# A change to a kernel

A Trainium2 kernel in raw Bass. Each change is traced through the code before it is run; then its result is given, and at the end why.

## The inputs

From the reference program:

~~~python
kernel_name = 'mk_conv_preact_d1_conv_nchw256_r4_664ca6'
_drawn_inputs = setup_inputs
def setup_inputs(seed: int=0):
    np.random.seed(seed)
    _w = jnp.asarray
    def _rec_inputs():
        import jax
        import jax.numpy as jnp
        _gk = jax.random.key(seed)
        x = -0.0003929 + 0.9999 * jax.random.normal(jax.random.fold_in(_gk, 1), (16, 64, 16, 16), jnp.float32)
        return x
    x = _rec_inputs()
    def _L0_conv_setup():
        import jax, jax.numpy as jnp
        import numpy as np
        HEADS = 8
        DIM_HEAD = 16
        DIM = 64
        HIDDEN = HEADS * DIM_HEAD
        EPS = 1e-05
        def group_norm(x, w, b, groups, eps=EPS):
            B, C, H, W = x.shape
            xg = x.reshape(B, groups, C // groups, H, W)
            mu = xg.mean(axis=(2, 3, 4), keepdims=True)
            var = xg.var(axis=(2, 3, 4), keepdims=True)
            xg = (xg - mu) * jax.lax.rsqrt(var + eps)
            x = xg.reshape(B, C, H, W)
            return x * w[None, :, None, None] + b[None, :, None, None]
        key = jax.random.key(seed)
        ks = jax.random.split(key, 4)
        B, H, W = (16, 16, 16)
        x = jax.random.normal(ks[0], (B, DIM, H, W), dtype=jnp.float32)
        qkv_w = jax.random.normal(ks[1], (3 * HIDDEN, DIM), dtype=jnp.float32) * 0.02
        qkv_b = jnp.zeros((3 * HIDDEN,), dtype=jnp.float32)
        out_w = jax.random.normal(ks[2], (DIM, HIDDEN), dtype=jnp.float32) * 0.02
        out_b = jnp.zeros((DIM,), dtype=jnp.float32)
        gn1_w = jnp.ones((DIM,), dtype=jnp.float32)
        gn1_b = jnp.zeros((DIM,), dtype=jnp.float32)
        gn2_w = jnp.ones((DIM,), dtype=jnp.float32)
        gn2_b = jnp.zeros((DIM,), dtype=jnp.float32)
        return {'x': x, 'gn1_w': gn1_w, 'gn1_b': gn1_b, 'qkv_w': qkv_w, 'qkv_b': qkv_b, 'out_w': out_w, 'out_b': out_b, 'gn2_w': gn2_w, 'gn2_b': gn2_b}
    _L0_conv_all = _L0_conv_setup()
    _L0_conv_in = {k: v for k, v in _L0_conv_all.items() if k in ('gn1_w', 'gn1_b', 'qkv_w', 'qkv_b', 'out_w', 'out_b', 'gn2_w', 'gn2_b')}
    del _L0_conv_all
    return {'x': x, 'L0_conv_gn1_w': _L0_conv_in['gn1_w'], 'L0_conv_gn1_b': _L0_conv_in['gn1_b'], 'L0_conv_qkv_w': _L0_conv_in['qkv_w'], 'L0_conv_qkv_b': _L0_conv_in['qkv_b'], 'L0_conv_out_w': _L0_conv_in['out_w'], 'L0_conv_out_b': _L0_conv_in['out_b'], 'L0_conv_gn2_w': _L0_conv_in['gn2_w'], 'L0_conv_gn2_b': _L0_conv_in['gn2_b']}
def setup_inputs(seed=0):
    import zlib
    import numpy as np
    out = dict(_drawn_inputs(seed))
    spreads = {'L0_conv_gn1_w': (1.0, 0.6),
     'L0_conv_gn1_b': (0.0, 0.507),
     'L0_conv_qkv_b': (0.0, 0.1),
     'L0_conv_out_b': (0.0, 0.1),
     'L0_conv_gn2_w': (1.0, 0.2),
     'L0_conv_gn2_b': (0.0, 0.1)}
    factors = {'L0_conv_qkv_w': 3.233}
    for name, (base, spread) in spreads.items():
        noise = np.random.default_rng([zlib.crc32(name.encode()), seed]).standard_normal(out[name].shape)
        drawn = base * np.exp(spread * noise) if base else spread * noise
        out[name] = jnp.asarray(drawn.astype(out[name].dtype))
    for name, factor in factors.items():
        out[name] = (out[name] * factor).astype(out[name].dtype)
    return out
~~~

## The kernel

This version passes the check below. Parts that the changes do not touch are left out, as marked.

~~~python
import numpy as np
import concourse.bass as bass
import concourse.mybir as mybir
from contextlib import ExitStack
F32 = mybir.dt.float32
F32R = mybir.dt.float32r
ALU = mybir.AluOpType
ACT = mybir.ActivationFunctionType
AX = mybir.AxisListType
IMAGES, CHANNELS, SIDE = 16, 64, 16
PIX = SIDE * SIDE
HEADS, DIM = 8, 16
HIDDEN = HEADS * DIM
PAIRS = IMAGES // 2
P = 2 * CHANNELS
CHUNKS = PIX // 128
BLOCKS = 2 * CHUNKS
GROUPS = 32
# ... lines 19 to 33 stand in the diff
        def sb(name, shape, dt=F32):
            return ctx.enter_context(nc.sbuf_tensor(name, shape, dt))
        def sem(name):
            return ctx.enter_context(nc.semaphore(name))
        def bank(name, shape):
            return ctx.enter_context(nc.psum_tensor(name, shape, F32))
# ... lines 40 to 46 stand in the diff
        bhigh = sb("bhigh", [P, 3 * HIDDEN], F32R)
        bsplit = sb("bsplit", [P, 3 * HIDDEN], F32R)
        ones = sb("ones", [P, 512], F32R)
        scales = sb("scales", [P, 512], F32R)
        xstat = sb("xstat", [P, PAIRS, 6])
        xmv = sb("xmv", [P, PAIRS, 2])
# ... lines 53 to 61 stand in the diff
        coef_p = sb("coef_p", [P, PAIRS])
        mean_r = sb("mean_r", [P, PAIRS])
        rest0 = sb("rest0", [P, PAIRS])
        xn = sb("xn", [P, 2, PIX])
        kmx = sb("kmx", [128, BLOCKS * HEADS])
        ek = sb("ek", [128, 2, BLOCKS * HIDDEN])
        tree = sb("tree", [128, BLOCKS * HEADS, 8])
        tree2 = sb("tree2", [128, BLOCKS * HEADS, 4])
        tree3 = sb("tree3", [128, BLOCKS * HEADS, 2])
        ks = sb("ks", [128, 2, BLOCKS * HEADS])
        rks = sb("rks", [128, BLOCKS * HEADS])
        vs = sb("vs", [128, 2, BLOCKS * HIDDEN])
        nqmax = sb("nqmax", [HIDDEN, 2, 2])
# ... lines 75 to 81 stand in the diff
        oc = sb("oc", [P, 2, PIX])
        osq = sb("osq", [P, PIX])
        ssq = sb("ssq", [P, 2])
        ve = sb("ve", [P, 2])
        orstd = sb("orstd", [P, 2])
        coef_o = sb("coef_o", [P, 2])
        skip = sb("skip", [P, PAIRS, PIX])
        res = sb("res", [P, PAIRS, PIX])
# ... lines 90 to 106 stand in the diff
        tree_step = sem("tree_step")
        ksum_ready, rks_ready, vs_ready = sem("ksum_ready"), sem("rks_ready"), sem("vs_ready")
        qmax_ready, qexp_ready, rq_ready = sem("qmax_ready"), sem("qexp_ready"), sem("rq_ready")
        ctx_done, ctxm_ready, fold_done, fold_ready = (
            sem("ctx_done"), sem("ctxm_ready"), sem("fold_done"), sem("fold_ready"))
        out_done, nb_ready = sem("out_done"), sem("nb_ready")
        ssq_ready, oc_ready, var_done = sem("ssq_ready"), sem("oc_ready"), sem("var_done")
        ve_ready, gn2_ready, coef_o_ready = sem("ve_ready"), sem("gn2_ready"), sem("coef_o_ready")
        skip_ready, res_ready = sem("skip_ready"), sem("res_ready")
        stored = sem("stored")
        def rows(image):
            return slice(image * CHANNELS, (image + 1) * CHANNELS)
# ... lines 119 to 125 stand in the diff
            if value > 0:
                eng.wait_ge(semaphore, value)
        def group_of(p):
            return next(g for g, (a, b) in enumerate(GROUPED) if p < b)
        def of(tensor, p):
            return tensor[:, p:p + 1]
        block = ctx.enter_context(nc.Block())
        @block.sync
        def _(sp):
            x_pair = x.rearrange("(p b) c n -> p (b c) n", b=2)
            o_pair = out.rearrange("(p b) c n -> p (b c) n", b=2)
            for n, (a, b) in enumerate(GROUPED):
                sp.dma_start(x_sb[:, a:b, :], x_pair[a:b].rearrange("p c n -> c p n")).then_inc(x_in[n], DMA)
            for p in range(PAIRS):
                sp.wait_ge(res_ready, p + 1)
                sp.dma_start(o_pair[p], res[:, p, :]).then_inc(stored, DMA)
# ... lines 142 to 158 stand in the diff
                r = p % 2
                pool.wait_ge(kexp_ready, p + 1)
                wait(pool, tree_step, 3 * p)
                e = ek[:, r, :].rearrange("p (g d) -> p g d", d=DIM)
                nc.gpsimd.tensor_tensor(tree[:], e[:, :, 0:8], e[:, :, 8:16], ALU.add).then_inc(tree_step, 1)
                pool.wait_ge(tree_step, 3 * p + 1)
                nc.gpsimd.tensor_tensor(tree2[:], tree[:, :, 0:4], tree[:, :, 4:8],
                                        ALU.add).then_inc(tree_step, 1)
                pool.wait_ge(tree_step, 3 * p + 2)
                wait(pool, ksum_ready, p)
                nc.gpsimd.tensor_tensor(tree3[:], tree2[:, :, 0:2], tree2[:, :, 2:4],
                                        ALU.add).then_inc(tree_step, 1)
                pool.wait_ge(tree_step, 3 * p + 3)
                wait(pool, rks_ready, p - 1)
                nc.gpsimd.tensor_tensor(ks[:, r, :], tree3[:, :, 0], tree3[:, :, 1],
                                        ALU.add).then_inc(ksum_ready, 1)
            def gn2_scale(p):
                if not there(p):
                    return
                r = p % 2
                pool.wait_ge(ve_ready, p + 1)
                wait(pool, coef_o_ready, p - 1)
                nc.gpsimd.tensor_tensor(orstd[:, r:r + 1], ve[:, r:r + 1], minus_half[:, 0:1],
                                        ALU.pow).then_inc(gn2_ready, 1)
# ... lines 183 to 203 stand in the diff
        def _(act):
            act.dma_start(par_avg[:], params).then_inc(par_in, DMA)
            act.dma_start(w_all[:, 0:3 * HIDDEN + CHANNELS], weights).then_inc(w_in, DMA)
            act.wait_ge(b_zero, 1)
            act.dma_start(brow[0:97:32, :], b_qkv).then_inc(b_in, DMA)
            act.dma_start(mats[:], matrices).then_inc(mats_in, DMA)
            act.preload_act_table(ACT.Exp)
            def bias_high():
# ... lines 212 to 225 stand in the diff
                r = p % 2
                act.wait_ge(ksub_ready, p + 1)
                nc.scalar.activation(ek[:, r, :], ek[:, r, :], ACT.Exp).then_inc(kexp_ready, 1)
            def query_exp(p):
                if not there(p):
                    return
                r = p % 2
                act.wait_ge(qmax_ready, p + 1)
                wait(act, out_done, p - 1)
                wait(act, rq_ready, p - 1)
                for image in range(2):
                    last = nc.scalar.activation(eq[:, r, image, :], q_ps[:, image, 0, :], ACT.Exp,
                                                bias=nqmax[:, r, image:image + 1],
                                                accum_out=qs[:, r, image:image + 1])
                last.then_inc(qexp_ready, 1)
            def fold_copy(p):
# ... lines 242 to 248 stand in the diff
                    last = nc.scalar.activation(fold[:, r, image, :], o_ps[r][:, folded(image)],
                                                ACT.Copy, scale=rq[:, r, image:image + 1])
                last.then_inc(fold_ready, 1)
            def squares(p):
                if not there(p):
# ... lines 254 to 257 left out
                wait(act, var_done, p - 1)
                nc.scalar.activation(osq[:], o_ps[r][:, 0:PIX], ACT.Square, bias=of(nb, r),
                                     accum_out=of(ssq, r)).then_inc(ssq_ready, 1)
            def centred(p):
                if not there(p):
                    return
                r = p % 2
# ... lines 265 to 282 stand in the diff
            fold_copy(PAIRS - 1)
            squares(PAIRS - 1)
            centred(PAIRS - 1)
        @block.tensor
        def _(pe):
            def warm_up(count, to):
                for n in range(count):
                    nc.tensor.matmul(to, ones[:, 0:128], ones[:], start=True, stop=True,
                                     skip_group_check=True)
# ... lines 292 to 311 stand in the diff
                                               xn[rows(image), r, chunk * 128:(chunk + 1) * 128],
                                               w_f[rows(image), KV], start=False, stop=(chunk == CHUNKS - 1),
                                               skip_group_check=True)
                        if chunk == CHUNKS - 1:
                            ins.then_inc(kv_done[image], 1)
            def queries(p):
                if not there(p):
# ... lines 319 to 324 stand in the diff
                for image in range(2):
                    nc.tensor.matmul(q_ps[:, image, 0, :], w_f[rows(image), Q], xn[rows(image), r, :],
                                     start=False, stop=True, skip_group_check=True).then_inc(q_done[image], 1)
            def context(p):
                if not there(p):
# ... lines 330 to 351 stand in the diff
                r = p % 2
                pe.wait_ge(fold_ready, p + 1)
                for image in range(2):
                    nc.tensor.matmul(o_ps[r][rows(image), MEAN:MEAN + 1],
                                           qs[:, r, image:image + 1].broadcast_to([HIDDEN, CHANNELS]),
                                           fold[:, r, image, CHANNELS:FOLDS], start=True, stop=True,
                                           skip_group_check=True)
            def outputs(p):
                if not there(p):
                    return
                r = p % 2
                pe.wait_ge(fold_ready, p + 1)
                pe.wait_ge(qexp_ready, p + 1)
                for image in range(2):
                    ins = nc.tensor.matmul(o_ps[r][rows(image), 0:PIX], fold[:, r, image, 0:CHANNELS],
                                           eq[:, r, image, :], start=True, stop=True, skip_group_check=True)
                ins.then_inc(out_done, 1)
            def variance(p):
                if not there(p):
                    return
# ... lines 372 to 466 stand in the diff
            def sum_output_weights():
                nc.vector.tensor_reduce(wo_sb[:, CHANNELS:FOLDS], wo_sb[:, 0:CHANNELS], AX.X,
                                        ALU.add).then_inc(wsum_step, 1)
            def mean_output_weights():
                dve.wait_ge(wsum_step, 1)
                nc.vector.tensor_scalar(wo_sb[:, CHANNELS:FOLDS], wo_sb[:, CHANNELS:FOLDS], 1.0 / IMAGE_SIZE,
                                        None, ALU.mult).then_inc(wsum_ready, 1)
            def prepare_bias():
                dve.wait_ge(bhigh_ready, 1)
                nc.vector.scalar_tensor_tensor(out=bsplit[:], in0=bhigh[:].bitcast(F32),
                                               scalar=par[:, LOW_ROW:LOW_ROW + 1], in1=brow[:],
                                               op0=ALU.mult, op1=ALU.add).then_inc(b_ready, 1)
# ... lines 479 to 485 left out
            def key_max(p):
                if not there(p):
                    return
                for image in range(2):
                    dve.wait_ge(kv_done[image], p + 1)
                wait(dve, ksub_ready, p)
                nc.vector.tensor_reduce(kmx[:], half_of(p, 0), AX.X, ALU.max).then_inc(kmax_ready, 1)
            def key_shift(p):
                if not there(p):
# ... lines 495 to 501 stand in the diff
                if not there(p):
                    return
                for image in range(2):
                    dve.wait_ge(q_done[image], p + 1)
                wait(dve, qexp_ready, p - 1)
                nc.vector.tensor_reduce(nqmax[:, p % 2, :], q_ps[:, :, 0, :], AX.X, ALU.max,
                                        negate=True).then_inc(qmax_ready, 1)
            def key_norm(p):
# ... lines 510 to 512 left out
                wait(dve, vs_ready, p)
                nc.vector.reciprocal(rks[:], ks[:, p % 2, :]).then_inc(rks_ready, 1)
            def last_key_sums():
# ... lines 516 to 518 left out
                nc.vector.tensor_reduce(ks[:, p % 2, :], ek[:, p % 2, :].rearrange("p (g d) -> p g d", d=DIM),
                                        AX.X, ALU.add).then_inc(ksum_ready, 1)
            def scale_values(p):
                if not there(p):
# ... lines 523 to 529 stand in the diff
                if not there(p):
                    return
                r = p % 2
# ... lines 533 to 546 stand in the diff
                r = p % 2
                wait(dve, obc_ready, 1)
                dve.wait_ge(out_done, p + 1)
                wait(dve, oc_ready, p - 1)
                nc.vector.tensor_tensor(of(nb, r), obc[:], o_ps[r][:, MEAN:MEAN + 1],
                                        ALU.subtract).then_inc(nb_ready, 1)
            def variance_eps(p):
                if not there(p):
                    return
                r = p % 2
                dve.wait_ge(var_done, p + 1)
                wait(dve, gn2_ready, p - 1)
                nc.vector.tensor_scalar(of(ve, r), o_ps[r][:, VAR:VAR + 1], 1.0 / PIX, EPS, ALU.mult,
                                        ALU.add).then_inc(ve_ready, 1)
            def output_scale(p):
                if not there(p):
                    return
                r = p % 2
                dve.wait_ge(gn2_ready, p + 1)
                nc.vector.tensor_scalar(of(coef_o, r), of(orstd, r), par[:, GN2_W:GN2_W + 1], None,
                                        ALU.mult).then_inc(coef_o_ready, 1)
            def finish(p):
                if not there(p):
                    return
                r = p % 2
                dve.wait_ge(coef_o_ready, p + 1)
                dve.wait_ge(oc_ready, p + 1)
                dve.wait_ge(skip_ready, p + 1)
                nc.vector.scalar_tensor_tensor(out=res[:, p, :], in0=oc[:, r, :], scalar=of(coef_o, r),
                                               in1=skip[:, p, :], op0=ALU.mult,
                                               op1=ALU.add).then_inc(res_ready, 1)
# ... lines 578 to 628 stand in the diff
            output_scale(PAIRS - 2)
            finish(PAIRS - 2)
            variance_eps(PAIRS - 1)
            output_scale(PAIRS - 1)
            finish(PAIRS - 1)
def kernel(**inputs):
    import concourse.bacc as bacc
    from concourse.bass_utils import run_bass_kernel_spmd
    arr = {k: np.ascontiguousarray(v) for k, v in inputs.items()}
    c = np.arange(P)
    names = ("gn1_w", "gn1_b", "out_b", "gn2_w", "gn2_b")
    low_row = np.where(c % 64 < 32, 0.0, -1.0).astype(np.float32)
# ... lines 641 to 648 stand in the diff
        "weights": np.concatenate([np.concatenate([arr["L0_conv_qkv_w"].T] * 2), arr["L0_conv_out_w"].T], axis=1),
        "b_qkv": np.stack([arr["L0_conv_qkv_b"]] * 4),
        "matrices": matrices,
# ... lines 652 to 659 left out
~~~

## The check

Each version is built for the chip and then run in the instruction-level simulator with its race detector on. The run must end, and the outputs must be finite and agree with the reference within bounds. A version can fail by a data race, a semaphore race, a deadlock, NaN or inf, wrong values, a read of memory that it has not written, or a refusal by the build. The simulator fills memory that was never written with NaN and refuses most reads of bytes that still belong to an earlier tile.

## Change 1, to the kernel above

~~~diff
--- before.py
+++ after.py
@@ -19,15 +19,18 @@
 GROUP_CH = CHANNELS // GROUPS
 EPS = 1e-5
 QSCALE = DIM ** -0.5
-GROUPED = ((0, 1), (1, 3), (3, 5), (5, 8))
-GN_STEPS = 6
+GROUPED = ((0, 1), (1, 2), (2, 4), (4, 8))
 DMA = 16
 GN1_W, GN1_B, OUT_B, GN2_W, GN2_B, LOW_ROW, PARAMS = range(7)
-CENTER, AVG_IMAGE, HEAD_MASK, MATRICES = range(4)
+TILE = 64
+TILES = HIDDEN // TILE
+CENTER, AVG_IMAGE, MATRICES = slice(0, P), slice(P, 2 * P), 2 * P + TILE
+HEAD_MASK = slice(2 * P, 2 * P + TILE)
 Q, KV = slice(0, HIDDEN), slice(HIDDEN, 3 * HIDDEN)
 FOLDS = CHANNELS + 1
 IMAGE_SIZE = CHANNELS * PIX
-WARM = (5, 6, 2, 2, 4)
+EARLY = 2
+WARM = (7, 3, 2, 3)
 def attention_kernel(nc, x, params, weights, b_qkv, matrices, out):
     ctx = ExitStack()
     with ctx:
@@ -40,7 +43,7 @@
         x_sb = sb("x_sb", [P, PAIRS, PIX])
         par_avg = sb("par_avg", [P, PARAMS + P])
         par, avg_group = par_avg[:, 0:PARAMS], par_avg[:, PARAMS:PARAMS + P]
-        mats = sb("mats", [P, MATRICES, P])
+        mats = sb("mats", [P, MATRICES])
         w_all = sb("w_all", [P, 3 * HIDDEN + FOLDS])
         w_f, wo_sb = w_all[:, 0:3 * HIDDEN], w_all[:, 3 * HIDDEN:]
         brow = sb("brow", [P, 3 * HIDDEN])
@@ -53,9 +56,11 @@
         dev = sb("dev", [P, PAIRS])
         dev2 = sb("dev2", [P, PAIRS])
         gvar = sb("gvar", [P, PAIRS])
-        pow_in = sb("pow_in", [P, PAIRS, 2])
-        rstd = sb("rstd", [P, PAIRS, 2])
-        minus_half = sb("minus_half", [P, 2 * PAIRS])
+        minus_mean_x = sb("minus_mean_x", [P, PAIRS])
+        scaled_mean = sb("scaled_mean", [P, PAIRS])
+        pow_in = sb("pow_in", [P, 2, PAIRS])
+        rstd = sb("rstd", [P, 2, PAIRS])
+        minus_half = sb("minus_half", [P, PAIRS])
         coef_a = sb("coef_a", [P, PAIRS])
         mean_a = sb("mean_a", [P, PAIRS])
         coef_b = sb("coef_b", [P, PAIRS])
@@ -75,7 +80,7 @@
         eq = sb("eq", [HIDDEN, 2, 2, PIX])
         qs = sb("qs", [HIDDEN, 2, 2])
         rq = sb("rq", [HIDDEN, 2, 2])
-        ctxm = sb("ctxm", [HIDDEN, 2, HIDDEN])
+        ctxm = sb("ctxm", [HIDDEN, 2, TILE])
         fold = sb("fold", [HIDDEN, 2, 2, FOLDS])
         obc = sb("obc", [P, 1])
         nb = sb("nb", [P, 2])
@@ -90,17 +95,22 @@
         kv_ps = [bank(f"kv_ps{u}", [128, 2, CHUNKS, 2, HEADS, DIM]) for u in range(2)]
         q_ps = bank("q_ps", [128, 2, 2, PIX])
         o_ps = [bank(f"o_ps{u}", [128, 512]) for u in range(2)]
-        MEAN, VAR = PIX, PIX + 1
+        MEAN, VAR = PIX + 2 * TILE, PIX + 2 * TILE + 1
+        AVG, OBC = 512 - 2 * PAIRS, 512 - 2 * PAIRS - 1
         gavg_banks = (o_ps[0], o_ps[1]) * 2
         x_in = [sem(f"x_in{n}") for n in range(len(GROUPED))]
         par_in, mats_in, w_in, b_in = (sem(n) for n in ("par_in", "mats_in", "w_in", "b_in"))
-        b_zero, ones_ready = sem("b_zero"), sem("ones_ready")
+        b_zero, ones_ready, scales_ready = sem("b_zero"), sem("ones_ready"), sem("scales_ready")
         w_ready, bhigh_ready, b_ready = sem("w_ready"), sem("bhigh_ready"), sem("b_ready")
         wsum_step, wsum_ready = sem("wsum_step"), sem("wsum_ready")
-        obc_done, obc_ready = sem("obc_done"), sem("obc_ready")
+        obc_ready = sem("obc_ready")
         xstat_ready, xmv_ready, gavg_done = sem("xstat_ready"), sem("xmv_ready"), sem("gavg_done")
-        gn_step, pow_ready, rstd_ready = sem("gn_step"), sem("pow_ready"), sem("rstd_ready")
-        coef_ready, xn_ready = sem("coef_ready"), sem("xn_ready")
+        dev_ready, dev2_ready, gvar_ready = sem("dev_ready"), sem("dev2_ready"), sem("gvar_ready")
+        mean_x_ready, scaled_ready = sem("mean_x_ready"), sem("scaled_ready")
+        pow_ready, rstd_ready, mean_a_ready = sem("pow_ready"), sem("rstd_ready"), sem("mean_a_ready")
+        pow0_ready, rstd0_ready, mean_r_ready = sem("pow0_ready"), sem("rstd0_ready"), sem("mean_r_ready")
+        coef_ready, rest_ready = sem("coef_ready"), sem("rest_ready")
+        xn_ready = [sem(f"xn_ready{u}") for u in range(2)]
         kv_done = [sem(f"kv_done{n}") for n in range(2)]
         q_done = [sem(f"q_done{n}") for n in range(2)]
         kmax_ready, ksub_ready, kexp_ready = sem("kmax_ready"), sem("ksub_ready"), sem("kexp_ready")
@@ -119,7 +129,7 @@
         def folded(image):
             return slice(image * FOLDS, (image + 1) * FOLDS)
         def context_of(r):
-            return o_ps[r][:, PIX:PIX + 2 * HIDDEN].rearrange("p (i d) -> p i d", i=2)
+            return o_ps[r][:, PIX:PIX + 2 * TILE].rearrange("p (i d) -> p i d", i=2)
         def there(p):
             return 0 <= p < PAIRS
         def wait(eng, semaphore, value):
@@ -142,17 +152,17 @@
             sp.wait_ge(stored, DMA * PAIRS)
         @block.gpsimd
         def _(pool):
-            nc.gpsimd.memset(brow[:], 0.0).then_inc(b_zero, 1)
             nc.gpsimd.memset(minus_half[:], -0.5)
-            nc.gpsimd.memset(ones[:].bitcast(F32), 1.0).then_inc(ones_ready, 1)
-            nc.gpsimd.memset(scales[:].bitcast(F32), QSCALE).then_inc(ones_ready, 1)
+            nc.gpsimd.memset(scales[:].bitcast(F32), QSCALE).then_inc(scales_ready, 1)
             def group_rstd(g):
                 a, b = GROUPED[g]
                 pool.wait_ge(pow_ready, g + 1)
-                nc.gpsimd.tensor_tensor(
-                    rstd[:, a:b, :], pow_in[:, a:b, :],
-                    minus_half[:, 2 * a:2 * b].rearrange("p (a t) -> p a t", t=2),
-                    ALU.pow).then_inc(rstd_ready, 1)
+                nc.gpsimd.tensor_tensor(rstd[:, 1, a:b], pow_in[:, 1, a:b], minus_half[:, a:b],
+                                        ALU.pow).then_inc(rstd_ready, 1)
+            def residual_rstd():
+                pool.wait_ge(pow0_ready, 1)
+                nc.gpsimd.tensor_tensor(rstd[:, 0, :], pow_in[:, 0, :], minus_half[:],
+                                        ALU.pow).then_inc(rstd0_ready, 1)
             def key_sums(p):
                 if not 0 <= p < PAIRS - 1:
                     return
@@ -183,21 +193,26 @@
             def residual(p):
                 if not there(p):
                     return
-                pool.wait_ge(coef_ready, group_of(p) + 1)
+                pool.wait_ge(rest_ready, 1)
                 nc.gpsimd.tensor_scalar(skip[:, p, :], x_sb[:, p, :], of(coef_p, p), of(rest0, p),
                                         ALU.mult, ALU.add).then_inc(skip_ready, 1)
             pool.wait_ge(par_in, DMA)
             group_rstd(0)
             group_rstd(1)
+            key_sums(0)
             group_rstd(2)
-            key_sums(0)
+            key_sums(1)
             group_rstd(3)
-            for i in range(1, PAIRS):
-                residual(i - 1)
+            residual_rstd()
+            key_sums(2)
+            for i in range(3, PAIRS):
+                residual(i - 3)
                 gn2_scale(i - 3)
                 key_sums(i)
+            residual(PAIRS - 3)
+            gn2_scale(PAIRS - 3)
+            residual(PAIRS - 2)
             residual(PAIRS - 1)
-            gn2_scale(PAIRS - 3)
             gn2_scale(PAIRS - 2)
             gn2_scale(PAIRS - 1)
         @block.scalar
@@ -212,14 +227,14 @@
                 act.wait_ge(b_in, DMA)
                 nc.scalar.activation(bhigh[:], brow[:], ACT.Copy).then_inc(bhigh_ready, 1)
             def affine(p):
-                if not there(p):
+                if not EARLY <= p < PAIRS:
                     return
                 act.wait_ge(coef_ready, group_of(p) + 1)
                 for image in range(2):
                     wait(act, kv_done[image], p - 1)
                     wait(act, q_done[image], p - 1)
                 nc.scalar.activation(xn[:, p % 2, :], x_sb[:, p, :], ACT.Identity, bias=of(coef_b, p),
-                                     scale=of(coef_a, p)).then_inc(xn_ready, 1)
+                                     scale=of(coef_a, p)).then_inc(xn_ready[p % 2], 1)
             def key_exp(p):
                 if not there(p):
                     return
@@ -242,7 +257,7 @@
                 if not there(p):
                     return
                 r = p % 2
-                act.wait_ge(fold_done, p + 1)
+                act.wait_ge(fold_done, 2 * TILES * (p + 1))
                 act.wait_ge(rq_ready, p + 1)
                 wait(act, out_done, p - 1)
                 for image in range(2):
@@ -265,18 +280,16 @@
                 wait(act, res_ready, p - 1)
                 nc.scalar.activation(oc[:, r, :], o_ps[r][:, 0:PIX], ACT.Identity,
                                      bias=of(nb, r)).then_inc(oc_ready, 1)
-            affine(0)
             bias_high()
-            affine(1)
             key_exp(0)
             query_exp(0)
             for i in range(1, PAIRS):
                 affine(i + 1)
+                fold_copy(i - 2)
                 key_exp(i)
-                fold_copy(i - 2)
-                query_exp(i)
                 squares(i - 2)
                 centred(i - 2)
+                query_exp(i)
             fold_copy(PAIRS - 2)
             squares(PAIRS - 2)
             centred(PAIRS - 2)
@@ -292,20 +305,36 @@
             def group_average(g):
                 a, b = GROUPED[g]
                 pe.wait_ge(xmv_ready, g + 1)
-                wait(pe, coef_ready, g - 1)
-                nc.tensor.matmul(gavg_banks[g][:, 0:2 * (b - a)], avg_group,
-                                 xmv[:, a:b, :], start=True, stop=True).then_inc(gavg_done, 1)
-            def keys_values(p):
-                if not there(p):
-                    return
-                r = p % 2
-                pe.wait_ge(xn_ready, p + 1)
+                wait(pe, pow_ready, g - 1)
+                ins = nc.tensor.matmul(gavg_banks[g][:, AVG:AVG + 2 * (b - a)], avg_group,
+                                       xmv[:, a:b, :], start=True, stop=True, skip_group_check=True)
+                if g == 2:
+                    pe.wait_ge(mats_in, DMA)
+                    ins = nc.tensor.matmul(gavg_banks[g][:, OBC:OBC + 1], mats[:, CENTER],
+                                           par[:, OUT_B:OUT_B + 1], start=True, stop=True,
+                                           skip_group_check=True)
+                ins.then_inc(gavg_done, 1)
+            def first_bias():
+                pe.wait_ge(b_in, DMA)
+                for image in range(2):
+                    one = slice(image * CHANNELS, image * CHANNELS + 32)
+                    nc.tensor.matmul(kv_ps[0][:, image, :, :, :, :], ones[one, 0:128].bitcast(F32),
+                                     brow[one, KV].unsqueeze(1).broadcast_to([32, CHUNKS, 2 * HIDDEN]),
+                                     start=True, stop=False, skip_group_check=True)
+            def bias(p):
+                r = p % 2
                 wait(pe, vs_ready, p - 1)
+                pe.wait_ge(b_ready, 1)
                 for image in range(2):
                     nc.tensor.matmul(kv_ps[r][:, image, :, :, :, :], ones[rows(image), 0:128],
                                      bsplit[rows(image), KV].unsqueeze(1).broadcast_to(
                                          [CHANNELS, CHUNKS, 2 * HIDDEN]),
                                      start=True, stop=False, skip_group_check=True)
+            def keys_values(p):
+                if not there(p):
+                    return
+                r = p % 2
+                pe.wait_ge(xn_ready[r], p // 2 + 1)
                 for chunk in range(CHUNKS):
                     for image in range(2):
                         ins = nc.tensor.matmul(kv_ps[r][:, image, chunk, :, :, :],
@@ -319,6 +348,9 @@
                     return
                 r = p % 2
                 wait(pe, qexp_ready, p)
+                pe.wait_ge(b_ready, 1)
+                pe.wait_ge(w_ready, 1)
+                pe.wait_ge(scales_ready, 1)
                 for image in range(2):
                     nc.tensor.matmul(q_ps[:, image, 0, :], bsplit[rows(image), Q], scales[rows(image), 0:PIX],
                                      start=True, stop=False, skip_group_check=True)
@@ -330,22 +362,32 @@
                     return
                 r = p % 2
                 pe.wait_ge(vs_ready, p + 1)
-                wait(pe, oc_ready, p - 1)
-                wait(pe, coef_ready, p + 3 if p < 2 else 0)
-                for blk in range(BLOCKS):
-                    image, chunk = divmod(blk, CHUNKS)
-                    cols = slice(blk * HIDDEN, (blk + 1) * HIDDEN)
-                    ins = nc.tensor.matmul(context_of(r)[:, image, :], vs[:, r, cols], ek[:, r, cols],
-                                           start=(blk == 0), stop=(chunk == CHUNKS - 1), skip_group_check=True)
-                ins.then_inc(ctx_done, 1)
+                wait(pe, ve_ready, p - 1)
+                if p < 2:
+                    pe.wait_ge(pow_ready, p + 3)
+                    pe.wait_ge(obc_ready, 1)
+                for image in range(2):
+                    for chunk in range(CHUNKS):
+                        for t in range(TILES):
+                            part = slice(t * TILE, (t + 1) * TILE)
+                            blk = (image * CHUNKS + chunk) * HIDDEN
+                            cols = slice(blk + t * TILE, blk + (t + 1) * TILE)
+                            ins = nc.tensor.matmul(context_of(r)[part, image, :], vs[:, r, cols], ek[:, r, cols],
+                                                   start=(image == 0 and chunk == 0), stop=(chunk == CHUNKS - 1),
+                                                   skip_group_check=True)
+                            if image == 1 and chunk == CHUNKS - 1:
+                                ins.then_inc(ctx_done, 1)
             def folds(p):
                 if not there(p):
                     return
                 pe.wait_ge(ctxm_ready, p + 1)
-                for image in range(2):
-                    ins = nc.tensor.matmul(o_ps[p % 2][:, folded(image)], ctxm[:, image, :], wo_sb,
-                                           start=(image == 0), stop=True, skip_group_check=True)
-                ins.then_inc(fold_done, 1)
+                wait(pe, wsum_ready, 1)
+                for image in range(2):
+                    for t in range(TILES):
+                        part = slice(t * TILE, (t + 1) * TILE)
+                        nc.tensor.matmul(o_ps[p % 2][part, folded(image)], ctxm[part, image, :], wo_sb[part, :],
+                                         start=(image == 0), stop=True,
+                                         skip_group_check=True).then_inc(fold_done, 1)
             def means(p):
                 if not there(p):
                     return
@@ -372,95 +414,100 @@
                 r = p % 2
                 pe.wait_ge(ssq_ready, p + 1)
                 pe.wait_ge(oc_ready, p + 1)
-                nc.tensor.matmul(o_ps[r][:, VAR:VAR + 1], mats[:, AVG_IMAGE, :], of(ssq, r),
+                nc.tensor.matmul(o_ps[r][:, VAR:VAR + 1], mats[:, AVG_IMAGE], of(ssq, r),
                                  start=True, stop=True, skip_group_check=True).then_inc(var_done, 1)
             early = kv_ps[1][:, 0, :, :, :, :]
-            pe.wait_ge(ones_ready, 2)
+            pe.wait_ge(ones_ready, 1)
             warm_up(WARM[0], early)
             pe.wait_ge(par_in, DMA)
             group_average(0)
+            first_bias()
             warm_up(WARM[1], early)
             group_average(1)
-            pe.wait_ge(w_ready, 1)
-            pe.wait_ge(b_ready, 1)
+            pe.wait_ge(w_in, DMA)
             keys_values(0)
             queries(0)
+            warm_up(WARM[2], early)
+            bias(1)
+            keys_values(1)
+            warm_up(WARM[3], o_ps[1][:])
             group_average(2)
-            warm_up(WARM[2], early)
-            keys_values(1)
-            group_average(3)
-            pe.wait_ge(mats_in, DMA)
-            pe.wait_ge(coef_ready, 3)
-            nc.tensor.matmul(o_ps[0][:, 0:1], mats[:, CENTER, :], par[:, OUT_B:OUT_B + 1],
-                             start=True, stop=True).then_inc(obc_done, 1)
-            pe.wait_ge(obc_ready, 1)
-            warm_up(WARM[4], o_ps[0][:])
-            pe.wait_ge(wsum_ready, 1)
-            for i in range(1, PAIRS):
-                queries(i)
+            for i in range(1, PAIRS + 1):
+                if i < PAIRS:
+                    queries(i)
+                if i == 2:
+                    group_average(3)
                 folds(i - 2)
                 means(i - 2)
                 outputs(i - 2)
-                keys_values(i + 1)
+                if i + 1 < PAIRS:
+                    bias(i + 1)
+                    keys_values(i + 1)
+                variance(i - 2)
                 context(i - 1)
-                variance(i - 2)
-            folds(PAIRS - 2)
-            means(PAIRS - 2)
-            outputs(PAIRS - 2)
-            context(PAIRS - 1)
-            variance(PAIRS - 2)
             folds(PAIRS - 1)
             means(PAIRS - 1)
             outputs(PAIRS - 1)
             variance(PAIRS - 1)
         @block.vector
         def _(dve):
-            def raw_stats(g):
-                a, b = GROUPED[g]
-                dve.wait_ge(x_in[g], DMA)
-                for p in range(a, b):
-                    nc.vector.bn_stats(xstat[:, p, :], x_sb[:, p, :]).then_inc(xstat_ready, 1)
+            nc.vector.memset(ones[:].bitcast(F32), 1.0).then_inc(ones_ready, 1)
+            nc.vector.memset(brow[:], 0.0).then_inc(b_zero, 1)
+            def raw_stats(p):
+                dve.wait_ge(x_in[group_of(p)], DMA)
+                nc.vector.bn_stats(xstat[:, p, :], x_sb[:, p, :]).then_inc(xstat_ready, 1)
             def channel_moments(g):
                 a, b = GROUPED[g]
                 for p in range(a, b):
                     dve.wait_ge(xstat_ready, p + 1)
                     ins = nc.vector.bn_aggr(xmv[:, p, :], xstat[:, p, :])
                 ins.then_inc(xmv_ready, 1)
-            def averages_of(g):
-                a, b = GROUPED[g]
-                return gavg_banks[g][:, 0:2 * (b - a)].rearrange("p (a t) -> p a t", t=2)
             def group_variance(g):
                 a, b = GROUPED[g]
-                avg, s = averages_of(g), GN_STEPS * g
+                avg = gavg_banks[g][:, AVG:AVG + 2 * (b - a)].rearrange("p (a t) -> p a t", t=2)
                 dve.wait_ge(gavg_done, g + 1)
                 nc.vector.tensor_tensor(dev[:, a:b], xmv[:, a:b, 0], avg[:, :, 0],
-                                        ALU.subtract).then_inc(gn_step, 1)
-                dve.wait_ge(gn_step, s + 1)
-                nc.vector.tensor_tensor(dev2[:, a:b], dev[:, a:b], dev[:, a:b], ALU.mult).then_inc(gn_step, 1)
-                dve.wait_ge(gn_step, s + 2)
-                nc.vector.tensor_tensor(gvar[:, a:b], dev2[:, a:b], avg[:, :, 1], ALU.add).then_inc(gn_step, 1)
-                dve.wait_ge(gn_step, s + 3)
-                nc.vector.tensor_scalar(pow_in[:, a:b, 0], gvar[:, a:b], EPS, None, ALU.add)
-                nc.vector.tensor_scalar(pow_in[:, a:b, 1], gvar[:, a:b], 1.0 + EPS, EPS * EPS,
+                                        ALU.subtract).then_inc(dev_ready, 1)
+                nc.vector.tensor_scalar(minus_mean_x[:, a:b], avg[:, :, 0], -1.0, None,
+                                        ALU.mult).then_inc(mean_x_ready, 1)
+                dve.wait_ge(dev_ready, g + 1)
+                nc.vector.tensor_tensor(dev2[:, a:b], dev[:, a:b], dev[:, a:b],
+                                        ALU.mult).then_inc(dev2_ready, 1)
+                dve.wait_ge(mean_x_ready, g + 1)
+                dve.wait_ge(par_in, DMA)
+                nc.vector.tensor_scalar(scaled_mean[:, a:b], minus_mean_x[:, a:b], par[:, GN1_W:GN1_W + 1],
+                                        None, ALU.mult).then_inc(scaled_ready, 1)
+                dve.wait_ge(dev2_ready, g + 1)
+                nc.vector.tensor_tensor(gvar[:, a:b], dev2[:, a:b], avg[:, :, 1],
+                                        ALU.add).then_inc(gvar_ready, 1)
+                dve.wait_ge(gvar_ready, g + 1)
+                nc.vector.tensor_scalar(pow_in[:, 1, a:b], gvar[:, a:b], 1.0 + EPS, EPS * EPS,
                                         ALU.mult, ALU.add).then_inc(pow_ready, 1)
             def group_coefficients(g):
                 a, b = GROUPED[g]
-                avg, s = averages_of(g), GN_STEPS * g
                 dve.wait_ge(rstd_ready, g + 1)
-                dve.wait_ge(par_in, DMA)
-                nc.vector.tensor_scalar(coef_a[:, a:b], rstd[:, a:b, 1], par[:, GN1_W:GN1_W + 1], None,
-                                        ALU.mult).then_inc(gn_step, 1)
-                nc.vector.tensor_scalar(coef_p[:, a:b], rstd[:, a:b, 0], 1.0, None, ALU.add)
-                nc.vector.tensor_tensor(mean_r[:, a:b], rstd[:, a:b, 0], avg[:, :, 0],
-                                        ALU.mult).then_inc(gn_step, 1)
-                dve.wait_ge(gn_step, s + 5)
-                nc.vector.tensor_tensor(mean_a[:, a:b], coef_a[:, a:b], avg[:, :, 0],
-                                        ALU.mult).then_inc(gn_step, 1)
-                nc.vector.tensor_scalar(rest0[:, a:b], mean_r[:, a:b], -1.0, par[:, GN2_B:GN2_B + 1],
-                                        ALU.mult, ALU.add)
-                dve.wait_ge(gn_step, s + 6)
-                nc.vector.tensor_scalar(coef_b[:, a:b], mean_a[:, a:b], -1.0, par[:, GN1_B:GN1_B + 1],
-                                        ALU.mult, ALU.add).then_inc(coef_ready, 1)
+                dve.wait_ge(scaled_ready, g + 1)
+                nc.vector.tensor_tensor(mean_a[:, a:b], rstd[:, 1, a:b], scaled_mean[:, a:b],
+                                        ALU.mult).then_inc(mean_a_ready, 1)
+                nc.vector.tensor_scalar(coef_a[:, a:b], rstd[:, 1, a:b], par[:, GN1_W:GN1_W + 1], None,
+                                        ALU.mult)
+                dve.wait_ge(mean_a_ready, g + 1)
+                nc.vector.tensor_scalar(coef_b[:, a:b], mean_a[:, a:b], par[:, GN1_B:GN1_B + 1], None,
+                                        ALU.add).then_inc(coef_ready, 1)
+            def residual_variance():
+                nc.vector.tensor_scalar(pow_in[:, 0, :], gvar[:], EPS, None, ALU.add).then_inc(pow0_ready, 1)
+            def residual_coefficients():
+                dve.wait_ge(rstd0_ready, 1)
+                nc.vector.tensor_tensor(mean_r[:], rstd[:, 0, :], minus_mean_x[:],
+                                        ALU.mult).then_inc(mean_r_ready, 1)
+                nc.vector.tensor_scalar(coef_p[:], rstd[:, 0, :], 1.0, None, ALU.add)
+                dve.wait_ge(mean_r_ready, 1)
+                nc.vector.tensor_scalar(rest0[:], mean_r[:], par[:, GN2_B:GN2_B + 1], None,
+                                        ALU.add).then_inc(rest_ready, 1)
+            def affine(p):
+                dve.wait_ge(coef_ready, group_of(p) + 1)
+                nc.vector.tensor_scalar(xn[:, p, :], x_sb[:, p, :], of(coef_a, p), of(coef_b, p), ALU.mult,
+                                        ALU.add).then_inc(xn_ready[p], 1)
             def prepare_weights():
                 dve.wait_ge(w_in, DMA)
                 nc.vector.tensor_scalar(w_f[:, Q], w_f[:, Q], QSCALE, None, ALU.mult).then_inc(w_ready, 1)
@@ -495,7 +542,7 @@
                     return
                 r = p % 2
                 dve.wait_ge(kmax_ready, p + 1)
-                wait(dve, ctx_done, p - 1)
+                wait(dve, ctx_done, TILES * (p - 1))
                 nc.vector.tensor_tensor(per_head(ek[:, r, :]), half_of(p, 0), spread(kmx[:]),
                                         ALU.subtract).then_inc(ksub_ready, 1)
             def query_max(p):
@@ -523,7 +570,7 @@
                     return
                 r = p % 2
                 dve.wait_ge(rks_ready, p + 1)
-                wait(dve, ctx_done, p - 1)
+                wait(dve, ctx_done, TILES * (p - 1))
                 nc.vector.tensor_tensor(per_head(vs[:, r, :]), half_of(p, 1), spread(rks[:]),
                                         ALU.mult).then_inc(vs_ready, 1)
             def mask_context(p):
@@ -533,14 +580,14 @@
                 dve.wait_ge(qexp_ready, p + 1)
                 wait(dve, fold_ready, p - 1)
                 nc.vector.reciprocal(rq[:, r, :], qs[:, r, :]).then_inc(rq_ready, 1)
-                dve.wait_ge(ctx_done, p + 1)
-                wait(dve, fold_done, p)
+                dve.wait_ge(ctx_done, TILES * (p + 1))
+                wait(dve, fold_done, 2 * TILES * p)
                 nc.vector.tensor_tensor(ctxm[:], context_of(r),
-                                        mats[:, HEAD_MASK, :].unsqueeze(1).broadcast_to([P, 2, HIDDEN]),
+                                        mats[:, HEAD_MASK].unsqueeze(1).broadcast_to([P, 2, TILE]),
                                         ALU.mult).then_inc(ctxm_ready, 1)
             def output_bias():
-                dve.wait_ge(obc_done, 1)
-                nc.vector.tensor_copy(obc[:], o_ps[0][:, 0:1]).then_inc(obc_ready, 1)
+                dve.wait_ge(gavg_done, 3)
+                nc.vector.tensor_copy(obc[:], gavg_banks[2][:, OBC:OBC + 1]).then_inc(obc_ready, 1)
             def minus_mean(p):
                 if not there(p):
                     return
@@ -578,51 +625,63 @@
             raw_stats(0)
             channel_moments(0)
             group_variance(0)
-            prepare_weights()
             raw_stats(1)
             channel_moments(1)
             group_coefficients(0)
+            affine(0)
             group_variance(1)
-            sum_output_weights()
+            prepare_weights()
             prepare_bias()
-            mean_output_weights()
+            key_max(0)
             group_coefficients(1)
-            raw_stats(2)
-            channel_moments(2)
-            key_max(0)
-            group_variance(2)
+            affine(1)
             key_shift(0)
             query_max(0)
-            group_coefficients(2)
+            raw_stats(2)
             raw_stats(3)
-            channel_moments(3)
+            channel_moments(2)
             key_max(1)
+            group_variance(2)
             output_bias()
             key_shift(1)
             key_norm(0)
-            group_variance(3)
+            group_coefficients(2)
             scale_values(0)
             query_max(1)
-            group_coefficients(3)
+            sum_output_weights()
+            for p in range(4, PAIRS):
+                raw_stats(p)
+            channel_moments(3)
+            mean_output_weights()
             for i in range(2, PAIRS):
                 key_max(i)
+                if i == 2:
+                    group_variance(3)
+                    residual_variance()
+                variance_eps(i - 3)
                 mask_context(i - 2)
                 key_shift(i)
                 key_norm(i - 1)
-                variance_eps(i - 3)
                 scale_values(i - 1)
+                if i == 2:
+                    group_coefficients(3)
+                minus_mean(i - 2)
                 query_max(i)
-                minus_mean(i - 2)
-                output_scale(i - 3)
-                finish(i - 3)
-            mask_context(PAIRS - 2)
+                if i == 2:
+                    residual_coefficients()
+                if i < PAIRS - 1:
+                    output_scale(i - 3)
+                    finish(i - 3)
             last_key_sums()
             variance_eps(PAIRS - 3)
             key_norm(PAIRS - 1)
             scale_values(PAIRS - 1)
+            mask_context(PAIRS - 2)
+            output_scale(PAIRS - 4)
+            finish(PAIRS - 4)
             minus_mean(PAIRS - 2)
+            mask_context(PAIRS - 1)
             output_scale(PAIRS - 3)
-            mask_context(PAIRS - 1)
             finish(PAIRS - 3)
             variance_eps(PAIRS - 2)
             minus_mean(PAIRS - 1)
@@ -641,8 +700,8 @@
     params = np.stack([np.concatenate([arr["L0_conv_" + n]] * 2) for n in names] + [low_row], axis=1)
     group = (c[:, None] // GROUP_CH == c[None, :] // GROUP_CH) / GROUP_CH
     image = (c[:, None] // CHANNELS == c[None, :] // CHANNELS) / CHANNELS
-    heads = c[:, None] // DIM == c[None, :] // DIM
-    matrices = np.stack([np.eye(P) - image, image, heads], axis=1).astype(np.float32)
+    heads = c[:, None] % TILE // DIM == c[None, :TILE] // DIM
+    matrices = np.concatenate([np.eye(P) - image, image, heads], axis=1).astype(np.float32)
     data = {
         "x": arr["x"].reshape(IMAGES, CHANNELS, PIX),
         "params": np.concatenate([params, group.astype(np.float32)], axis=1),
~~~

### Trace

1. The hunks in order.
 - Constants: `GROUPED` becomes (0,1),(1,2),(2,4),(4,8); `TILE`=64, `TILES`=2; matrix slices; `EARLY`; `WARM`.
 - Buffers: `mats` [P,320]; `minus_mean_x` and `scaled_mean` new; `pow_in`/`rstd` [P,2,8]; `minus_half` [P,8]; `ctxm` [128,2,64].
 - PSUM columns of `o_ps`: context 256..383, `MEAN` 384, `VAR` 385, `OBC` 495, `AVG` 496. Many semaphores; `xn_ready` becomes a pair.
 - Pool: two memsets leave; `residual_rstd` is new; loop shifted. ACT: affine only from p=2; loop reordered.
 - PE: `first_bias`, split `bias`, 64-wide context and folds, new schedule. DVE: memsets, the statistics chain, `affine(0)`/`affine(1)`, new schedule. Host: the `matrices` layout.

2. Do the new `o_ps` columns overlap? Group 3 takes 2*4=8 columns, 496..503; group 2 takes 496..499 plus 495. Folds use 0..129 and outputs 0..255. All lie inside 512 and are disjoint, apart from folds under outputs, where `means` and `outputs` wait `fold_ready`.

3. First reads. `ones`: DVE memset, then `ones_ready` 1, awaited by PE. `brow`: DVE memset, `b_zero`, ACT waits, DMA, `b_in`; `first_bias` waits `b_in`. It reads rows 0..31 and 64..95, where only rows 0 and 64 are nonzero, so one copy of the bias is added per image. In the split version row 32 carries the low part, so the value agrees. `kv_ps[0]` has one 2 KiB bank per image, so the two row tiles write different banks. `minus_half` is memset on Pool and read there at the same partitions, hence by the same Q7 core. `scales` is covered by `scales_ready`.

4. `keys_values(0)` waits `w_in` and reads only KV columns, while DVE scales only Q columns. `queries` waits `w_ready` and `b_ready`. No byte is shared.

5. Can `xn_ready` be met by a wrong increment? `xn_ready[0]` gets DVE p=0, then ACT p=2,4,6. ACT `affine(2)` waits `kv_done` and `q_done` of 1, which come after PE's wait for 1. `affine(3)` likewise waits for 2. The same waits protect the overwritten half of `xn`. Closed.

6. Statistics banks. `group_average(2)` rewrites `o_ps[0]` and waits `pow_ready` 1; group 3 waits 2. Every read of `avg` precedes the `pow_ready` instruction on DVE, including `minus_mean_x`. `warm_up(WARM[3], o_ps[1][:])` overwrites group 1's averages: PE has passed `keys_values(1)`, hence `affine(1)`, `coef_ready` 2, `rstd_ready` 2 and `pow_ready` 2. `context(0)` waits `pow_ready` 3 and `obc_ready`; `context(1)` waits 4. Thus DVE has finished reading before PE writes that bank.

7. DVE chain read-after-write: `dev`, `dev2`, `gvar`, `scaled_mean` and `mean_a` each have a wait. The Trainium skill warns that the pipeline flush does not make a same-engine dependency safe. `coef_a` carries no increment, but `coef_b` follows it in the FIFO, and `affine` waits `coef_ready`. `residual_variance` reads all of `gvar` after the wait for `gvar_ready` 4. `rest_ready` follows `coef_p` and `rest0`. Signs: `mean_a` = -mean*w*rstd, so adding GN1_B is right; `rest0` likewise.

8. Context in halves. For image 0 chunk 0, t=0 starts on partitions 0..63 and t=1 on 64..127, separate quadrants. PSUM flags are cleared per bank × quadrant, by the Trainium skill's PSUM page. Image 1 starts with `start=False` on columns whose bits are now clear, so it overwrites, then chunk 1 adds. Only diagonal 64×64 blocks are kept; heads are 16 wide, so none crosses 64. The mask `c % 64 // 16 == c' // 16` matches.

9. Folds: `ctxm[part]` against `wo_sb[part]`, K=64, output on the same 64 partitions. Can different row tiles collide in one bank? t=0 writes quadrants 0,1 and t=1 quadrants 2,3. The PSUM page quotes a vendor rule against different row tiles in one bank, yet measures the error for the same bank × quadrant. The printed writes are in disjoint quadrants. This remains the riskiest access.

10. Counts. Folds give 4 increments per pair and context 2; waits are `2*TILES*(p+1)` and `TILES*(p+1)`. Could context p+1 fill the wait of p? PE runs `folds(i-2)`, which waits `ctxm_ready` i-1, before `context(i-1)`, so the earlier wait has passed. `folds` p+1 needs `mask_context(p+1)`, which waits `fold_done` 4(p+1). Closed.

11. Bank reuse: `context(p)` now waits `ve_ready` p-1. For p=2 that is `variance_eps(0)`, after `var_done` 1, which PE issued only after `oc_ready` 1. So the ACT reads, `MEAN` and `VAR` are all done.

12. Deadlock, start. DVE `key_max(0)` needs `keys_values(0)`, which needs `affine(0)` and `w_in`, both earlier. `group_variance(2)` needs `gavg_done` 3, which needs `keys_values(1)`, `xmv_ready` 3 and `mats_in`; all precede. This chain also covers DVE's mask read. Pool does `key_sums(0)` before `group_rstd(2)`; it needs `key_exp(0)`, fed by `key_shift(0)`, earlier on DVE. ACT `affine(2)` waits `coef_ready` 3, issued before `query_max(1)`.

13. Trip i=2. `group_variance(3)` needs PE past `queries(2)`, hence `query_exp(1)`, fed by `query_max(1)` before the loop. `minus_mean(0)` needs `fold_copy(0)`, which follows `affine(3)` needing `coef_ready` 3. `residual_coefficients` needs `residual_rstd`, after `group_rstd(3)`. PE `variance(0)` needs ACT `centred(0)`, free after `minus_mean(0)`.

14. Middle trip i=5: `centred(3)` waits `res_ready` 2, which `finish(1)` gave in trip 4. `context(4)` waits `ve_ready` 3, from `variance_eps(2)` earlier in DVE's trip 5. Pool `gn2_scale(2)` needs `ve_ready` 3 and `coef_o_ready` 1, both in hand.

15. End. Trip 7 skips `finish(4)`; `centred(5)` waits only `res_ready` 4. After the loop `mask_context(6)` releases `folds(6)`. `finish(4)` precedes the need of `centred(6)`. `minus_mean(6)` lets `variance(6)` and then `context(7)` run, before `mask_context(7)`. `finish(5)` frees `centred(7)`. PE covers `queries` 0..7, `bias` 1..7 and `context` 0..7; Pool covers `residual` and `gn2_scale` 0..7.

16. Weighing: no cycle, unordered pair or uninitialised byte was found. The riskiest access is the two-row-tile folds write in one bank, closed by `o_ps[p % 2][part, folded(image)]` with disjoint quadrants. The forecast is a pass.

Verdict before the run: it passes the check (chance of passing: 84 in 100).

### Result

The version failed with a data race.

~~~text
RaceCondition: Single-core race (core 0)
READ(minus_half) without proper synchronization with prior op WRITE(minus_half) which is Pool instruction #5, but this READ is only synchronized with Pool instructions through #4.
Prior Instruction I-75 :  PL Memset out=[dt.float32@minus_half_set:[[8, 128], [1, 8]]] mode=Const constant=3204448256 
Current Instruction I-79 :  PL TensorTensor wait:S[pow_ready]>=1 out=[dt.float32@rstd_set+8:[[16, 128], [1, 1]]] in=[dt.float32@pow_in_set+8:[[16, 128], [1, 1]], dt.float32@minus_half_set:[[8, 128], [1, 1]]] op=AluOpType.pow  update:S[rstd_ready]++1
~~~

## Trying a fix

Pool instruction #5 is the memset of `minus_half`; the read in `group_rstd(0)` is ordered only behind Pool instructions through #4. Its own wait is `pow_ready` >= 1. Before the change, PE waited for `ones_ready` 2, raised by Pool memsets that follow `minus_half`, before `group_average(0)`; through `gavg_done` and `pow_ready` that order came back to Pool. Moving `ones` to DVE and the increment of `scales` to `scales_ready` cut it: `scales_ready` is awaited only in `queries`, which no later than `queries(0)` follows both early averages. Step 3 relied on the same Q7 core instead, but no completion is awaited. A repair can make Pool await an increment at or after the memset. The existing one of `scales` follows it, and one wait before `group_rstd(0)` covers `residual_rstd` and `gn2_scale` too. No other printed memset has lost its wait.

~~~diff
--- before.py
+++ after.py
@@ -198,4 +198,5 @@
                                         ALU.mult, ALU.add).then_inc(skip_ready, 1)
             pool.wait_ge(par_in, DMA)
+            pool.wait_ge(scales_ready, 1)
             group_rstd(0)
             group_rstd(1)
~~~

`scales_ready` reaches 1 when the memset after that of `minus_half` completes, the same kind of later-instruction signal that `ones_ready` gave before the change. All Pool powers follow the wait. Nothing precedes the `scales` memset that depends on Pool's later work, so no cycle is added, and the count stays 1 for PE. The remaining risk is a second fault hidden behind this early stop, chiefly in the 64-wide folds or the new schedule; a pass is expected. Chance of passing: 83 in 100.

The patched version passed the check.

The run confirms that awaiting `scales_ready` gives the `minus_half` read the order it lacked, and that no second fault shows in this check; the patched version was not run on a chip. It is a real completion order and covers every Pool power. `group_rstd(0)` now also waits for the `scales` memset, so any overlap of the two is given up. The change itself stays whole.

## Why change 1 failed

The checker credits a Pool read only with earlier Pool instructions whose completion some semaphore chain or an explicit drain proves; queue order alone does not count. For these two instructions the message shows that queue order did not count. Before the change, `pe.wait_ge(ones_ready, 2)` stood ahead of `group_average(0)`, and the `scales` memset, which follows that of `minus_half`, supplied the second count. The change moved the increment of `scales` to `scales_ready`, which PE awaits only in `queries`; this, and not the move of `ones` alone, cut the order.

On a chip (not run), likely only the checker objects: both operands start at partition 0, so each Q7 core reads what it wrote itself. The Trainium skill's GPSIMD page limits its stale-read warning to partitions a different core wrote, and calls each core's queue strict FIFO on the TensorE page.

The trace in hindsight. Step 3 went wrong. It closed the place with "`minus_half` is memset on Pool and read there at the same partitions, hence by the same Q7 core". That answers what the hardware would likely do, but the check runs a race detector, and it was assumed to accept same-engine order without a semaphore.

The printed code showed otherwise. Every dependent Pool pair in `key_sums` has its own wait, such as `pool.wait_ge(tree_step, 3 * p + 1)`, over operands starting at the same partition. Step 1 noted that "two memsets leave" Pool, but no step asked which later reads relied on their increments.

Step 16 carried the error on by stating that no unordered pair was found, and named the folds write as riskiest; the patched version keeps that write and passes.

To carry over. When an instruction moves to another engine, or its increment to another semaphore, or a wait for it goes, trace which earlier writes on the old engine were proved complete only through that increment and wait, same-engine reads on Pool included.
